# A change to a kernel

A Trainium2 kernel in raw Bass. Each change is traced through the code before it is run; then its result is given, and at the end why.

## The inputs

The reference program's inputs, by name, type and shape:

~~~text
L0_attn_h_t: float32 [1, 2048, 128]
L0_attn_W_DQ: float32 [128, 32]
L0_attn_b_DQ: float32 [32]
L0_attn_W_UQ: float32 [32, 1024]
L0_attn_b_UQ: float32 [1024]
L0_attn_W_DKV: float32 [128, 32]
L0_attn_b_DKV: float32 [32]
L0_attn_W_UK: float32 [32, 1024]
L0_attn_b_UK: float32 [1024]
L0_attn_W_UV: float32 [32, 1024]
L0_attn_b_UV: float32 [1024]
L0_attn_W_QR: float32 [32, 256]
L0_attn_b_QR: float32 [256]
L0_attn_W_KR: float32 [128, 32]
L0_attn_b_KR: float32 [32]
L0_attn_W_O: float32 [1024, 128]
L0_attn_b_O: float32 [128]
L0_ffn_gate_w: float32 [8, 128]
L0_ffn_down_w: float32 [8, 64, 128]
L0_ffn_down_b: float32 [8, 64]
L0_ffn_up_w: float32 [8, 128, 64]
L0_ffn_up_b: float32 [8, 128]
L1_attn_W_emb: float32 [2048, 128]
L1_attn_W_anchor: float32 [64, 64]
L1_attn_W_out: float32 [128, 1024]
L1_attn_b_out: float32 [128]
L1_ffn_w_gate: float32 [128, 8]
L1_ffn_w_g: float32 [8, 128, 176]
L1_ffn_w_u: float32 [8, 128, 176]
L1_ffn_w_d: float32 [8, 176, 128]
~~~

## The kernel

This version passes the check below. Parts that the changes do not touch are left out, as marked.

~~~python
from contextlib import ExitStack
import concourse.bass as bass
from concourse import mybir
ALU = mybir.AluOpType
ACT = mybir.ActivationFunctionType
AX = mybir.AxisListType
F32 = mybir.dt.float32
F32R = mybir.dt.float32r
U32 = mybir.dt.uint32
P = 128
BLK = 512
TPB = BLK // P
EPS = 1e-5
def build_kernel(nc, d, out):
    S, D = d["L0_attn_h_t"].shape[1:]
    NT = S // P
    NB = S // BLK
    C = d["L0_attn_W_DQ"].shape[1]
    H = d["L0_attn_W_QR"].shape[1] // C
    DK = d["L0_attn_W_UQ"].shape[1] // H
# ... lines 21 to 23 left out
    assert D == P and DK == P and NT == 16 and H == 8 and C == 32
    ctx = ExitStack()
    with ctx:
# ... lines 27 to 81 left out
        uq = sb("uq", [C1, H * DK])
        uk = sb("uk", [C1, H * DK])
        uv = sb("uv", [C1, H * DK])
        w_o = sb("w_o", [P, H, D])
        b_o = sb("b_o", [1, D])
        uqT = sb("uqT", [P, H, P])
        ukT = sb("ukT", [P, H, P])
        ukb = sb("ukb", [P, H])
        uvT = sb("uvT", [P, H, C1])
        qr_at = sb("qr_at", [P, H, P])
# ... lines 92 to 97 left out
        w_a_lo = sb("w_a_lo", [P, H1 * A], F32R)
        w_oT = sb("w_oT", [P, HP, D])
        w_v = sb("w_v", [P, H1, D])
        gate0T = sb("gate0T", [P, E])
        gate1_hi = sb("gate1_hi", [P, E], F32R)
        gate1_lo = sb("gate1_lo", [P, E], F32R)
        up_x = sb("up_x", [P, E // 2, D])
        hsum = sb("hsum", [P, NB + 1])
        sel = sb("sel", [P, E // 2, 2, BN])
        sel_dT = sb("sel_dT", [P, P])
        sel_uT = sb("sel_uT", [P, D])
        sel_b = sb("sel_b", [P, 1])
        top_w = sb("top_w", [P, 1])
        pooled = sb("pooled", [P, 1])
        hid0 = sb("hid0", [P, 2, BLK])
        bias0 = sb("bias0", [P, D])
        gb = sb("gb", [E, P])
        g8 = sb("g8", [1, 7, E])
        gi = sb("gi", [1, E], U32)
        g1 = sb("g1", [1, 8])
        nrm2 = sb("nrm2", [P, H1, A])
        attn = ctx.enter_context(ExitStack())
        def sb(name, shape, dt=F32, stack=attn):
            return stack.enter_context(nc.sbuf_tensor(name, shape, dt))
        SH, ONE0, ONE1 = 3 * C, 3 * C + 1, 3 * C + 3
        KBUF = 3
        rest = sb("rest", [P, 467])
        wa_hi = sb("wa_hi", [P, H, P], F32R)
        wa_lo = sb("wa_lo", [P, H, P], F32R)
        kcol = sb("kcol", [P, H])
        kcol_m = sb("kcol_m", [P, H])
        unit = sb("unit", [P, 8])
        kk = sb("kk", [P, S], F32R)
        key = sb("key", [P, KBUF, S], F32R)
        q_rows = sb("q_rows", [P, NB, BLK], F32R)
        q_cols = sb("q_cols", [P, NB, BLK], F32R)
        val = sb("val", [P, NT, C])
        proj = sb("proj", [P, H, D])
        ones_v = sb("ones_v", [P, C])
        mean_v = sb("mean_v", [P, 1])
        nmx = sb("nmx", [P, 2, TPB], F32R)
        E_SH, E_ONE, M_KEY, M_CQ, M_KK, B_CQ, B_CQM = range(7)
        ld_x = [sem(f"ld_x{b}") for b in range(NB)]
        ld_k, ld_p, ld_u, ld_q, ld_w = sem("ld_k"), sem("ld_p"), sem("ld_u"), sem("ld_q"), sem("ld_w")
        N_LD_K, N_LD_P, N_LD_U, N_LD_Q, N_LD_W = 3, 7, 4, 4, 5
        N_ONES, N_CONST = 16, 18
        s_const, s_zero, s_unit = sem("s_const"), sem("s_zero"), sem("s_unit")
        s_st, s_mv, s_ve, s_rstd, s_hn = sem("s_st"), sem("s_mv"), sem("s_ve"), sem("s_rstd"), sem("s_hn")
        s_hT_ps, s_hT = sem("s_hT_ps"), sem("s_hT")
        s_wT_ps, s_wT, s_place = sem("s_wT_ps"), sem("s_wT"), sem("s_place")
        s_a_ps, s_wah, s_wal, s_kb_ps, s_kb = sem("s_a_ps"), sem("s_wah"), sem("s_wal"), sem("s_kb_ps"), sem("s_kb")
        s_bkm = sem("s_bkm")
        s_kk_ps, s_cq_ps, s_val_ps = sem("s_kk_ps"), sem("s_cq_ps"), sem("s_val_ps")
        s_kkh, s_cqh, s_kk, s_cq, s_val, s_qcol = (sem(n) for n in ("s_kkh", "s_cqh", "s_kk", "s_cq", "s_val", "s_qcol"))
        s_g_ps, s_g, s_b_ps, s_gb, s_gbias = sem("s_g_ps"), sem("s_g"), sem("s_b_ps"), sem("s_gb"), sem("s_gbias")
        RING = NT
        CPB = NT // 2
        NBLK = H * NB
        NCHUNK = NBLK * CPB
# ... lines 157 to 163 stand in the diff
        prob = sb("prob", [P, RING, BLK])
        part = sb("part", [P, 2, NG, BLK])
        pair = sb("pair", [P, 2, BLK])
        den_sb = sb("den_sb", [P, BLK])
        den = sb("den", [P, 2, TPB])
        mx = sb("mx", [P, 2, TPB, 4])
        u_sb = sb("u_sb", [P, 2, BLK])
        rden = sb("rden", [P, 2, TPB])
        s_aside = sem("s_aside")
        s_kps, s_kh, s_key = sem("s_kps"), sem("s_kh"), sem("s_key")
        s_mps, s_mrd, s_sel = sem("s_mps"), sem("s_mrd"), sem("s_nmx")
        s_shift = sem("s_shift")
        s_sc, s_exp, s_pv, s_sum = sem("s_sc"), sem("s_exp"), sem("s_pv"), sem("s_sum")
        s_late, s_pair = sem("s_late"), sem("s_pair")
        def begun(n):
            return 4 if n == 0 else 5 * n + 4
        def paired(n):
            return 5 * n + 7
        s_join = sem("s_join")
        s_usb, s_ops, s_rden, s_acc = sem("s_usb"), sem("s_ops"), sem("s_rden"), sem("s_acc")
        s_ones, s_densb, s_dend = sem("s_ones"), sem("s_densb"), sem("s_dend")
        s_den_ps, DEN_PS0 = s_place, 1
        SUMS_AT, OUT_AT = 1, 6
        BANK, BEFORE, holds = {}, {}, {}
        def place_item(item, bank):
            BANK[item], BEFORE[item], holds[bank] = bank, holds.get(bank), item
        turn = 0
        for x in range(2 * LEAD):
            place_item(("rows", x), 3 + x % 4)
# ... lines 193 to 203 stand in the diff
                    todo.append(("sums", n - 2))
                if slot == OUT_AT and 2 <= n < NBLK - 1:
                    todo.append(("out", n - 2))
            for item in todo:
                place_item(item, 3 + turn % 4)
                turn += 1
        for item, bank in ((("sums", NBLK - 3), 4), (("out", NBLK - 3), 6), (("sums", NBLK - 2), 5), (("norm", 0), 3),
                           (("out", NBLK - 2), 5), (("sums", NBLK - 1), 6), (("norm", 1), 4), (("out", NBLK - 1), 5)):
            place_item(item, bank)
        attn.close()
        late = ctx.enter_context(ExitStack())
        def sb(name, shape, dt=F32):
            return late.enter_context(nc.sbuf_tensor(name, shape, dt))
        hT_hi = sb("hT_hi", [P, S], F32R)
        hT_lo = sb("hT_lo", [P, S], F32R)
        w_hi = [sb(f"w_hi{n}", [P, E * M1], F32R) for n in range(3)]
        with ExitStack() as over:
            w_lo = [over.enter_context(nc.sbuf_tensor(f"w_lo{n}", [P, E * M1], F32R)) for n in range(3)]
        w_raw = [sb(f"w_raw{n}", [P, E * M1]) for n in range(3)]
        cen = emb[:, :, :].rearrange("p (b t) d -> p b (t d)", b=2).rearrange("p b (h a) -> p b h a", a=A)
        prb_hT = hT[:, :, :].rearrange("p (b x) n -> p b (x n)", b=2).rearrange("p b (h a) -> p b h a", a=A)
        prb = [prb_hT[:, 0], prb_hT[:, 1], prb2[:, :, :]]
        nrm = [sb("nrm0", [P, H1, A]), hid0[:, :, :].rearrange("p x n -> p (x n)").rearrange("p (h a) -> p h a", a=A), nrm2]
        phalf = [t.rearrange("p (h a) -> p h a", a=A // 2)
                 for t in (sel[:, :, :, :].rearrange("p j k c -> p (j k c)"), up_x[:, :, :].rearrange("p j n -> p (j n)"))]
        tmax = sb("tmax", [P, 2, H1])
        tsum = sb("tsum", [P, 2, H1])
        trec = sb("trec", [P, 2, H1])
        yT, zz = w_out, w_oT
        asum = sb("asum", [P, 4, HP])
        apart = sb("apart", [P, HP, NT])
        top1 = sb("top1", [P, TPB, E])
        idx1 = sb("idx1", [P, TPB, E], U32)
        idf1 = sb("idf1", [P, 2, TPB, E])
        pd = sb("pd", [P, 2, 4, TPB])
        eq = sb("eq", [P, 4, TPB, E])
        gw = sb("gw", [P, NB, TPB, E])
        def layernorm(tag, wait_x, whole, by_scalar=NB, signals=None, first=0):
            names = ("st", "mv", "ve", "rstd", "hn", "ps", "hT", "lo") + (("nmr", "hns") if by_scalar < NB else ())
            s = signals or {n: sem(f"s_{tag}_{n}") for n in names}
            def normed(eng, b):
                if b < by_scalar:
                    eng.wait_ge(s["hn"], TPB * (first + b + 1))
                else:
                    eng.wait_ge(s["hns"], TPB * (b - by_scalar + 1))
            def on_vector_stats(dve, b):
                wait_x(dve, b)
                for i in range(TPB):
                    dve.bn_stats(stats[:, b % 2, i, :], X[:, TPB * b + i, :]).then_inc(s["st"], 1)
                if b >= 2:
                    dve.wait_ge(s["rstd"], first + b - 1)
                    if b - 2 >= by_scalar:
                        dve.wait_ge(s["nmr"], 2 * (b - 2 - by_scalar) + 1)
                for i in range(TPB):
                    dve.wait_ge(s["st"], TPB * (first + b) + i + 1)
                    dve.bn_aggr(mv[:, b % 2, i, :], stats[:, b % 2, i, :]).then_inc(s["mv"], 1)
            def on_gpsimd(pool, b):
                pool.wait_ge(s["mv"], TPB * (first + b + 1))
                if b >= 2:
                    normed(pool, b - 2)
                pool.tensor_scalar(vare[:, b % 2, :], mv[:, b % 2, :, 1], EPS, None, ALU.add).then_inc(s["ve"], 1)
                pool.wait_ge(s["ve"], first + b + 1)
                pool.tensor_tensor(rstd[:, b % 2, :], vare[:, b % 2, :], mhalf[:, :], ALU.pow).then_inc(s["rstd"], 1)
                if b >= by_scalar:
                    pool.tensor_scalar(nmr[:, b % 2, :], mv[:, b % 2, :, 0], -1.0, None, ALU.mult).then_inc(s["nmr"], 1)
                    pool.wait_ge(s["nmr"], 2 * (b - by_scalar) + 1)
                    pool.wait_ge(s["rstd"], first + b + 1)
                    pool.tensor_tensor(nmr[:, b % 2, :], nmr[:, b % 2, :], rstd[:, b % 2, :], ALU.mult).then_inc(s["nmr"], 1)
            def norm(eng, b):
                if b >= by_scalar:
                    eng.wait_ge(s["nmr"], 2 * (b - by_scalar + 1))
                else:
                    eng.wait_ge(s["rstd"], first + b + 1)
# ... lines 277 to 289 left out
            def on_scalar(act, b, bank):
                act.wait_ge(s["ps"], first + b + 1)
# ... lines 292 to 295 left out
            def on_vector_lo(dve, b, bank):
                cols = slice(b * BLK, (b + 1) * BLK)
                dve.wait_ge(s["hT"], first + b + 1)
# ... lines 299 to 332 left out
        def pieces(c):
            first, behind = c * P, (c + 1) * P
            return [(e, max(e * M1, first) - first, min((e + 1) * M1, behind) - first)
                    for e in range(E) if e * M1 < behind and (e + 1) * M1 > first]
# ... lines 337 to 342 left out
        GATE_STEPS, READ_SCORES, DIFF = 11, 2, 4
# ... lines 344 to 355 left out
        with nc.Block() as block:
            @block.sync
            def _(sp):
# ... lines 359 to 373 left out
                for r in (C, 3 * C):
                    sp.dma_start(qr_at[0:C, :, r:r + C], d["L0_attn_W_QR"].rearrange("c (h r) -> c h r", h=H)).then_inc(ld_q, 16)
                    sp.dma_start(qr_at[C:C1, :, r:r + C], d["L0_attn_b_QR"].rearrange("(a h r) -> a h r", a=1, h=H)).then_inc(ld_q, 16)
                load_heads(uv, "UV", ld_w)
                sp.dma_start(b_v[:, :], row("L0_attn_b_DKV").to_broadcast([P, C])).then_inc(ld_w, 16)
                sp.dma_start(w_o[:, :, :], d["L0_attn_W_O"].rearrange("(h k) n -> k h n", h=H)).then_inc(ld_w, 16)
# ... lines 380 to 444 left out
            def _(act):
# ... lines 446 to 465 left out
                def weights_T(j):
                    act.wait_ge(s_wT_ps, j + 1)
                    t_ps = ps[:, 4 + j, 0:H * C1].rearrange("p (h c) -> p h c", h=H)
                    if j == 0:
                        for x in range(3):
                            act.copy(uqT[:, :, x * C:(x + 1) * C], t_ps[:, :, 0:C])
                        act.copy(uqT[:, :, ONE0:ONE1], t_ps[:, :, C:C1].to_broadcast([P, H, 2])).then_inc(s_wT, 1)
# ... lines 473 to 482 left out
                def queries_hi(b, bank):
                    act.wait_ge(s_cq_ps, b + 1)
                    act.activation(q_rows[:, b, :], ps[:, bank, :], ACT.Identity, bias=unit[:, B_CQM:B_CQM + 1],
                                   scale=unit[:, M_CQ:M_CQ + 1]).then_inc(s_cqh, 1)
# ... lines 487 to 489 left out
                def folded():
                    for m in range(2):
                        act.wait_ge(s_g_ps, m + 1)
                        act.copy(proj[:, 4 * m:4 * (m + 1), :], ps[:, BANK["folded", m], :].rearrange("p (h n) -> p h n", h=4)).then_inc(s_g, 1)
                def keys_hi(e, bank):
                    h, b = e // NB, e % NB
                    if e == 4 * NB:
                        act.wait_ge(s_kb, 4)
                    act.wait_ge(s_kps, e + 1)
                    act.activation(key[:, h % KBUF, b * BLK:(b + 1) * BLK], ps[:, bank, :], ACT.Identity, bias=kcol_m[:, h:h + 1],
                                   scale=unit[:, M_KEY:M_KEY + 1]).then_inc(s_kh, 1)
                def sums(n):
                    act.wait_ge(s_pv, NW * (n + 1))
                    if n >= 2:
                        act.wait_ge(s_ops, n - 1)
                    act.copy(u_sb[:, n % 2, :].rearrange("r (i p) -> r i p", i=TPB),
                             ps[:, U, :].rearrange("r (p i) -> r i p", i=TPB)).then_inc(s_usb, 1)
                def sums_out(n):
                    act.wait_ge(s_ones, n + 1)
                    if n >= 1:
                        act.wait_ge(s_dend, 16 * NG * n)
                    if n < NBLK - 1:
                        act.copy(den_sb[:, 0:P], ps[:, BANK["sums", n], 0:P]).then_inc(s_densb, 1)
                    else:
                        act.copy(den_sb[:, :].rearrange("r (i p) -> r i p", i=TPB),
                                 ps[:, BANK["sums", n], :].rearrange("r (p i) -> r i p", i=TPB)).then_inc(s_densb, 1)
                def exponential(n, t):
                    g = NT * n + t
                    act.wait_ge(s_sc, g + 1)
                    if g >= RING and t == 0:
                        act.wait_ge(s_pv, NW * (n - 1) + 1)
                        act.wait_ge(s_sum, begun(n - 1))
                    elif g >= RING and t == 2 * NG:
                        act.wait_ge(s_pv, NW * n)
                        act.wait_ge(s_late, 16 * n)
                    elif g >= RING and t == 3 * NG:
                        act.wait_ge(s_pair, 2 * n)
                    act.activation(prob[:, g % RING, :], ps[:, g % 3, :], ACT.Exp, scale=SCALE).then_inc(s_exp, 1)
                rows_T(0)
                rows_T(1)
                act.wait_ge(s_bkm, 1)
                act.wait_ge(s_bkm, 2)
                latents_hi(0, 0)
                act.wait_ge(s_zero, 3)
                weights_T(0)
                weights_T(1)
                latents_hi(1, U)
                queries_hi(0, 3)
                rows_T(2)
                absorbed_hi(0)
                rows_T(3)
                act.wait_ge(s_kb, 2)
                keys_hi(0, 3)
                keys_hi(1, 5)
                weights_T(2)
                latents_hi(2, 0)
                latents_hi(3, 2)
                keys_hi(2, U)
                keys_hi(3, 0)
                act.wait_ge(s_b_ps, 2)
                act.copy(g_bias[:, :], ps[:, 1, 0:D]).then_inc(s_gbias, 1)
                absorbed_hi(1)
                queries_hi(1, 0)
                for n in range(NBLK):
                    for t in range(NT):
                        if t == 4 and n >= 1:
                            sums(n - 1)
                        if t == 2 * SUMS_AT + 2 and n >= 2:
# ... lines 558 to 567 stand in the diff
                        if n == NBLK - 1 and t == 10:
                            ln0_act(act, 0, 3)
                ln0_act(act, 1, 4)
                sums_out(NBLK - 1)
                sums(NBLK - 1)
                act.wait_ge(s_an_ps, 1)
                act.wait_ge(s_aside, NB + 1)
                act.copy(anchors2[0:A, 0:A], ps[0:A, 0, 0:A]).then_inc(s_an, 1)
                act.copy(anchors2[A:P, A:P], ps[0:A, 0, 0:A]).then_inc(s_an, 1)
                act.activation(gate0T[:, :], ps[:, 0, AT_GATE:AT_GATE + E], ACT.Copy, scale=1.0 / S).then_inc(s_an, 1)
                act.wait_ge(s_up_ps, 1)
                act.copy(up_x[:, :, :], ps[:, 7, :].rearrange("p (j n) -> p j n", j=E // 2)).then_inc(s_upx, 1)
                ln0_act(act, 2, 3)
                def anchors_hi(m):
                    act.wait_ge(s_wa_ps, m + 1)
                    act.copy(w_a_hi[:, m * BLK:(m + 1) * BLK], ps[:, 7 - 2 * m, :]).then_inc(s_wa2, 1)
                def values1(r):
                    act.wait_ge(s_wv_ps, r + 1)
                    act.copy(w_v[:, bass.ds(8 * (r // 2) + r % 2, 4, step=2), :],
                             ps[:, V_BANK[r], :].rearrange("p (h n) -> p h n", h=4)).then_inc(s_wv, 1)
                def hidden(b):
                    act.wait_ge(s_h0_ps, b + 1)
                    if b >= 2:
                        act.wait_ge(s_y0_ps, b - 1)
                    act.activation(hid0[:, b % 2, :], ps[:, 6 + b % 2, :], ACT.Gelu, bias=sel_b[:, :]).then_inc(s_h0, 1)
                for m in range(2):
                    act.wait_ge(s_wo_ps, m + 1)
                    act.copy(w_oT[:, 4 * m:4 * (m + 1), :], ps[:, 1 + m, :].rearrange("p (h n) -> p h n", h=4)).then_inc(s_wo, 1)
                anchors_hi(0)
                anchors_hi(1)
                act.wait_ge(s_gv, 2)
                act.activation(g8[:, EXPD, :], g8[:, TOP, :], ACT.Exp, bias=g1[:, 0:1], accum_out=g1[:, 1:2]).then_inc(s_ge, 1)
                act.activation(warm[:, :], ones_row[:, 0:1], ACT.Gelu)
                ln0_act(act, 3, 4)
                act.wait_ge(s_sd_ps, 1)
                act.copy(sel_dT[:, :], ps[:, 3, 0:P]).then_inc(s_sdT, 1)
                values1(0)
                act.wait_ge(s_gb_ps, 1)
                act.copy(gb[:, :], ps[0:E, 0, AT_GB:AT_GB + P]).then_inc(s_gbc, 1)
                act.wait_ge(s_selb, 1)
                hidden(0)
                act.wait_ge(s_tw, 1)
                act.activation(sel_uT[:, :], ps[:, 2, 0:D], ACT.Copy, scale=top_w[:, :]).then_inc(s_suT, 1)
                act.wait_ge(s_b0_ps, 1)
                act.copy(bias0[:, :], ps[:, 0, AT_BIAS:AT_BIAS + D]).then_inc(s_b0, 1)
                hidden(1)
                hidden(2)
                hidden(3)
                act.activation(warm[:, :], ones_row[:, 0:1], ACT.Exp)
                values1(1)
                ln1_act(act, 0, T1_BANK[0])
                ln1_norm(act, 1)
                values1(2)
                ln1_act(act, 1, T1_BANK[1])
                ln1_norm(act, 2)
                values1(3)
                ln1_act(act, 2, T1_BANK[2])
                for t in range(NT + LAG1):
                    if t == 1:
                        ln1_norm(act, 3)
# ... lines 628 to 700 left out
            def _(pool):
# ... lines 702 to 758 left out
                def spread_row(r, rows):
                    v = spread_f[r:r + rows, :, :]
# ... lines 761 to 774 left out
                def tiles(n, first, count):
                    at = (NT * n + first) % RING
                    return prob[:, at:at + count, :]
# ... lines 778 to 872 left out
            def _(dve):
# ... lines 874 to 890 left out
                def queries_lo(b, bank):
                    dve.wait_ge(s_cqh, b + 1)
                    dve.scalar_tensor_tensor(out=q_rows[:, b, :], in0=ps[:, bank, :], scalar=unit[:, B_CQ:B_CQ + 1],
                                             in1=q_rows[:, b, :].bitcast(F32), op0=ALU.add, op1=ALU.subtract).then_inc(s_cq, 1)
# ... lines 895 to 899 left out
                def keys_lo(e, bank):
                    h, b = e // NB, e % NB
                    part_of = key[:, h % KBUF, b * BLK:(b + 1) * BLK]
                    dve.wait_ge(s_kh, e + 1)
                    dve.scalar_tensor_tensor(out=part_of, in0=ps[:, bank, :], scalar=kcol[:, h:h + 1], in1=part_of.bitcast(F32),
                                             op0=ALU.add, op1=ALU.subtract).then_inc(s_key, 1)
                def chunk_max(lin):
                    n, c = lin // CPB, lin % CPB
                    if lin < LEAD:
                        at = 2 * (c // TPB)
                        dve.wait_ge(s_mps, 2 * lin + 2)
                        dve.tensor_reduce(mx[:, n % 2, c % TPB, at:at + 2], ps[:, BANK["rows", 2 * lin]:BANK["rows", 2 * lin] + 2, :], AX.X,
                                          ALU.max).then_inc(s_mrd, 2)
                        return
                    for j in range(2):
                        at = 2 * (c // TPB) + j
                        dve.wait_ge(s_mps, 2 * lin + j + 1)
                        dve.tensor_reduce(mx[:, n % 2, c % TPB, at:at + 1], ps[:, BANK["rows", 2 * lin + j], :], AX.X,
                                          ALU.max).then_inc(s_mrd, 1)
                def minus_max(n):
                    dve.wait_ge(s_mrd, 2 * CPB * (n + 1))
# ... lines 921 to 931 left out
                    dve.wait_ge(s_val_ps, 1)
                    dve.tensor_tensor(val[:, :, :], ps[:, U, :].rearrange("p (t c) -> p t c", c=C),
                                      b_v[:, :].unsqueeze(1).to_broadcast([P, NT, C]), ALU.add).then_inc(s_val, 1)
                def denominators(n):
                    if n < NBLK - 1:
                        dve.wait_ge(s_dend, 16 * NG * (n + 1))
                        dve.reciprocal(rden[:, n % 2, :], den[:, n % 2, :]).then_inc(s_rden, 1)
                    else:
                        dve.wait_ge(s_den_ps, DEN_PS0 + 1)
                        dve.reciprocal(rden[:, n % 2, :], ps[:, BANK["sums", n], 0:TPB]).then_inc(s_rden, 1)
                def accumulate(n):
                    k = n % NB
                    dve.wait_ge(s_ops, n + 1)
                    if n < NB:
                        dve.wait_ge(s_aside, k + 1)
                    dve.wait_ge(s_rden, n + 1)
                    for i in range(TPB):
                        xt = X[:, TPB * k + i, :]
                        last = dve.scalar_tensor_tensor(out=xt, in0=ps[:, BANK["out", n], i * P:(i + 1) * P], scalar=rden[:, n % 2, i:i + 1], in1=xt,
                                                        op0=ALU.mult, op1=ALU.add)
                    last.then_inc(s_acc, 1)
                dve.memset(qr_at[:, :, :], 0.0).then_inc(s_zero, 1)
                dve.memset(w_cq[:, SH:P], 0.0)
                dve.memset(uqT[:, :, :], 0.0).then_inc(s_zero, 1)
                dve.memset(ukT[:, :, :], 0.0).then_inc(s_zero, 1)
                norm_stats(0)
                norm_stats(1)
                norm(0)
                norm_stats(2)
                norm(1)
                norm_stats(3)
                norm(2)
                dve.wait_ge(s_bkm, 1)
                dve.wait_ge(s_bkm, 2)
                latents_lo(0, 0)
                norm(3)
                latents_lo(1, U)
                queries_lo(0, 3)
                absorbed_lo(0)
                key_biases(0, 6)
                keys_lo(0, 3)
                keys_lo(1, 5)
                latents_lo(2, 0)
                chunk_max(0)
                latents_lo(3, 2)
                chunk_max(1)
                keys_lo(2, U)
                keys_lo(3, 0)
                for lin in range(2, CPB):
                    chunk_max(lin)
                    if lin == 4:
                        dve.wait_ge(s_b_ps, 1)
                        dve.wait_ge(ld_w, 16 * N_LD_W)
                        dve.tensor_tensor(g_b[:, :], ps[0:1, 1, 0:D], b_o[:, :], ALU.add).then_inc(s_gb, 1)
                minus_max(0)
                queries_lo(1, 0)
                absorbed_lo(1)
                key_biases(1, 1)
                for lin in range(CPB, LEAD):
# ... lines 991 to 1006 stand in the diff
                            accumulate(n - 2)
                        if n == NBLK - 2 and slot == 7:
                            ln0_stats(dve, 0)
                        if n == NBLK - 1:
                            if slot == 0:
                                ln0_norm(dve, 0)
                            elif slot == 3:
                                denominators(n - 2)
                                accumulate(n - 2)
                                ln0_stats(dve, 1)
                            elif slot == 5:
                                ln0_norm(dve, 1)
                            elif slot == 7:
                                denominators(n - 1)
                                accumulate(n - 1)
                                ln0_stats(dve, 2)
                ln0_norm(dve, 2)
                denominators(NBLK - 1)
                accumulate(NBLK - 1)
                ln0_stats(dve, 3)
                dve.wait_ge(ln0["hT"], NB + 3)
                dve.tensor_reduce(hsum[:, NB:NB + 1], hsum[:, 0:NB - 1], AX.X, ALU.add).then_inc(s_pooled, 1)
                ln0_norm(dve, 3)
                dve.wait_ge(s_pool_ps, 1)
                dve.wait_ge(s_pooled, 1)
                dve.tensor_tensor(pooled[:, :], ps[:, 0, AT_POOL:AT_POOL + 1], hsum[:, NB:NB + 1], ALU.add).then_inc(s_pooled, 1)
                done = [0]
                def step(ins):
                    ins.then_inc(s_gv, 1)
                    done[0] += 1
                    dve.wait_ge(s_gv, done[0])
                logits = ps[0:1, 0, AT_LOGIT:AT_LOGIT + E]
                dve.wait_ge(s_lg, 1)
                step(dve.max(g8[:, TOP, :], logits))
                step(dve.tensor_scalar(g1[:, 0:1], g8[:, TOP, 0:1], -1.0, None, ALU.mult))
                step(dve.max_index(gi[:, :], g8[:, TOP, :], logits))
                step(dve.tensor_copy(g8[:, IDX, :], gi[:, :]))
                dve.tensor_tensor(g8[:, OH0:OH1 + 1, :], iota8[0:1, :].unsqueeze(1).to_broadcast([1, 2, E]),
                                  g8[:, IDX, 0:2].unsqueeze(2).to_broadcast([1, 2, E]), ALU.is_equal).then_inc(s_oh, 1)
                dve.wait_ge(s_oh_ps, 2)
                dve.tensor_tensor(sel[:, :, :, :].rearrange("p j k c -> p (j k) c"), half_eye[:, :].unsqueeze(1).to_broadcast([P, E, BN]),
                                  ps[:, 0, AT_OH:AT_OH + E].unsqueeze(2).to_broadcast([P, E, BN]), ALU.mult).then_inc(s_pick, 1)
                dve.wait_ge(s_ge, 1)
                step(dve.scalar_tensor_tensor(out=g1[:, 2:3], in0=g1[:, 1:2], scalar=1e-8, in1=g8[:, EXPD, 0:1], op0=ALU.mult, op1=ALU.add))
                step(dve.tensor_tensor(g1[:, 3:4], g1[:, 2:3], g8[:, EXPD, 1:2], ALU.add))
                step(dve.reciprocal(g1[:, 4:5], g1[:, 3:4]))
                step(dve.tensor_scalar(g1[:, 5:7], g8[:, EXPD, 0:2], g1[:, 4:5], None, ALU.mult))
                dve.wait_ge(s_oh, 1)
                step(dve.tensor_tensor(g8[:, CW0:CW1 + 1, :], g8[:, OH0:OH1 + 1, :], g1[:, 5:7].unsqueeze(2).to_broadcast([1, 2, E]), ALU.mult))
                step(dve.tensor_tensor(g8[:, IDX, :], g8[:, CW0, :], g8[:, CW1, :], ALU.add))
                dve.wait_ge(s_su_ps, 1)
                dve.tensor_copy(sel_b[:, :], ps[:, 2, D:D + 1]).then_inc(s_selb, 1)
                def anchors_lo(m):
                    cols = slice(m * BLK, (m + 1) * BLK)
                    dve.wait_ge(s_wa2, m + 1)
                    dve.tensor_tensor(w_a_lo[:, cols], ps[:, 7 - 2 * m, :], w_a_hi[:, cols].bitcast(F32), ALU.subtract).then_inc(s_wa_lo, 1)
                def stream0(b):
                    dve.wait_ge(s_y0_ps, b + 1)
                    dve.wait_ge(s_xb, b + 1)
# ... lines 1066 to 1130 left out
                def gate_top(b):
                    first = GATE_STEPS * b
# ... lines 1133 to 1137 left out
                    dve.wait_ge(s_d1, first + 1)
# ... lines 1139 to 1141 left out
                    dve.wait_ge(s_d1, first + READ_SCORES)
                    dve.tensor_copy(idf1[:, b % 2, :, :], idx1[:, :, :]).then_inc(s_d1, 1)
                    dve.tensor_tensor(pd[:, b % 2, 0, :], top1[:, :, 1], top1[:, :, 0], ALU.subtract).then_inc(s_d1, 1)
                def gate_weights(b):
                    first = GATE_STEPS * b
                    dve.wait_ge(s_d1, first + DIFF)
# ... lines 1148 to 1152 left out
                    dve.wait_ge(s_d1, first + 8)
# ... lines 1154 to 1156 left out
                    dve.wait_ge(s_d1, first + 10)
# ... lines 1158 to 1216 left out
            def _(pe):
# ... lines 1218 to 1222 left out
                def weights_T(j, w):
                    for h in range(H):
                        last = pe.transpose(ps[:, 4 + j, h * C1:(h + 1) * C1], w[:, h * DK:(h + 1) * DK], ident[0:C1, 0:C1])
                    last.then_inc(s_wT_ps, 1)
                def spin(count, bank):
                    for _ in range(count):
# ... lines 1229 to 1231 left out
                def queries(b, bank):
                    pe.matmul(ps[:, bank, :], w_cq[:, :], hT[:, b, :], start=True, stop=True).then_inc(s_cq_ps, 1)
# ... lines 1234 to 1246 left out
                def folded():
                    for h in range(H):
                        for j in range(NG):
                            last = pe.matmul(ps[C * j:C * (j + 1), BANK["folded", h // 4], (h % 4) * D:(h % 4 + 1) * D], uvT[:, h, 0:C],
# ... lines 1251 to 1253 left out
                def chunks_read(count):
                    pe.wait_ge(s_mrd, 2 * min(count, NCHUNK))
                def keys(e, bank):
                    h, b = e // NB, e % NB
                    cols = kk[:, b * BLK:(b + 1) * BLK]
                    pe.matmul(ps[:, bank, :], wa_hi[:, h, :], cols, start=True, stop=False)
                    pe.matmul(ps[:, bank, :], wa_lo[:, h, :], cols, start=False, stop=True).then_inc(s_kps, 1)
                def half_rows(lin, j):
                    n, c = lin // CPB, lin % CPB
                    h, k = n // NB, n % NB
                    i, half = c % TPB, c // TPB
                    if n % NB == 0 and i == 0 and j == 0:
                        pe.wait_ge(s_key, NB * h + 2 * (half + 1))
                    if h == 0 and c == 0 and j == 0:
                        pe.wait_ge(s_cq, k + 1)
                    c0 = (2 * half + j) * BLK
                    pe.matmul(ps[:, BANK["rows", 2 * lin + j], :], q_rows[:, k, i * P:(i + 1) * P], key[:, h % KBUF, c0:c0 + BLK],
                              start=True, stop=True).then_inc(s_mps, 1)
                def rows(lin):
                    half_rows(lin, 0)
                    half_rows(lin, 1)
# ... lines 1275 to 1282 left out
                def bank_read(item):
                    kind, x = BEFORE[item]
                    if kind == "rows":
                        pe.wait_ge(s_mrd, x + 1)
                    elif kind == "keys":
                        pe.wait_ge(s_key, x + 1)
                    elif kind == "queries":
                        pe.wait_ge(s_cq, x + 1)
                    elif kind == "folded":
                        pe.wait_ge(s_g, x + 1)
                    elif kind == "norm":
                        pe.wait_ge(ln0["hT"], NB + x + 1)
                    elif kind == "sums":
                        pe.wait_ge(s_densb, x + 1)
                    elif kind == "out":
                        pe.wait_ge(s_acc, x + 1)
                def output(n):
                    bank_read(("out", n))
# ... lines 1301 to 1303 left out
                    for i in range(TPB):
                        last = pe.matmul(ps[:, BANK["out", n], i * P:(i + 1) * P], u_sb[:, n % 2, i * P:(i + 1) * P], proj[:, n // NB, :],
# ... lines 1306 to 1320 left out
                def totals(n):
                    if n == 0:
                        pe.wait_ge(s_const, N_CONST)
                    bank_read(("sums", n))
                    pe.wait_ge(s_join, 16 * (n + 1))
                    parts = [fin[:, g, :] for g in range(2)]
                    for g, of in enumerate(parts):
                        for x in range(NG):
                            last = pe.matmul(ps[C * x:C * (x + 1), BANK["sums", n], 0:P], ones_v[:, :], of[:, x * P:(x + 1) * P],
                                             start=(g == 0), stop=(g == len(parts) - 1))
                    last.then_inc(s_ones, 1)
                def last_totals(g):
                    n = NBLK - 1
                    if g == 2:
                        bank_read(("sums", n))
                    pe.wait_ge(s_exp, NT * n + NG * (g + 1))
                    for x in range(NG):
                        last = pe.matmul(ps[C * x:C * (x + 1), BANK["sums", n], :], ones_v[:, :], prob[:, (NT * n + NG * g + x) % RING, :],
# ... lines 1339 to 1341 left out
                def first_totals():
                    n = NBLK - 1
                    pe.wait_ge(s_sum, begun(n))
                    for g in range(NG):
                        pe.matmul(ps[C * g:C * (g + 1), BANK["sums", n], :], ones_v[:, :], part[:, n % 2, g, :], start=False, stop=False)
                def last_denominators():
                    pe.wait_ge(s_densb, NBLK)
                    for i in range(TPB):
                        last = pe.matmul(ps[:, BANK["sums", NBLK - 1], i:i + 1], den_sb[:, i * P:(i + 1) * P], mean_v[:, :], start=True, stop=True)
# ... lines 1351 to 1364 left out
                queries(0, 3)
                rows_T(2)
                pe.wait_ge(s_wT, 2)
                pe.wait_ge(s_place, 1)
                pe.wait_ge(ld_q, 16 * N_LD_Q)
                absorbed(0)
                key_biases(0, 6)
                rows_T(3)
                pe.wait_ge(s_wal, 1)
                pe.wait_ge(s_kk, 1)
                pe.wait_ge(s_cq, 1)
                keys(0, 3)
                pe.wait_ge(s_kk, 2)
                keys(1, 5)
                pe.wait_ge(ld_w, 16 * N_LD_W)
                pe.wait_ge(s_kb, 1)
                weights_T(2, uv)
                pe.wait_ge(s_hT, 3)
                latents(2, 0)
                pe.wait_ge(s_hT, 4)
                latents(3, 2)
                rows(0)
                pe.wait_ge(s_wT, 3)
                rows(1)
                pe.wait_ge(s_kk, 3)
                keys(2, U)
                pe.wait_ge(s_kk, 4)
                keys(3, 0)
                chunks_read(1)
                rows(2)
                chunks_read(2)
                rows(3)
                for h in range(H):
                    last = pe.matmul(ps[0:1, 1, 0:D], uvT[:, h, C:C1], w_o[:, h, :], start=(h == 0), stop=(h == H - 1))
                last.then_inc(s_b_ps, 1)
                chunks_read(3)
                rows(4)
                chunks_read(4)
                rows(5)
                absorbed(1)
                chunks_read(5)
                rows(6)
                pe.wait_ge(s_gb, 1)
                key_biases(1, 1)
                pe.wait_ge(s_const, N_ONES)
                pe.matmul(ps[:, 1, 0:D], ones_row[:, :], g_b[:, :], start=True, stop=True).then_inc(s_b_ps, 1)
                chunks_read(6)
                rows(7)
                queries(1, 0)
                for t in range(2 * TPB):
                    values(t)
                chunks_read(7)
                rows(8)
                chunks_read(8)
                rows(9)
                for t in range(2 * TPB, 3 * TPB):
                    values(t)
                pe.wait_ge(s_kb, 3)
                pe.wait_ge(s_gbias, 1)
                pe.wait_ge(s_cq, 2)
# ... lines 1425 to 1445 stand in the diff
                            last.then_inc(s_val_ps, 1)
                        if slot == 5 and n == 0:
                            bank_read(("folded", 0))
                            bank_read(("folded", 1))
                            folded()
                        if slot == OUT_AT and 2 <= n < NBLK - 1:
                            output(n - 2)
                        if slot == 6:
                            weighted(n, 0)
                        if slot == 1 and n >= 1:
                            weighted(n - 1, 1)
                        if slot == SUMS_AT and n >= 2:
                            totals(n - 2)
                        if n == NBLK - 1:
                            if slot == 2:
                                output(n - 2)
                            elif slot == 4:
                                totals(n - 1)
                                bank_read(("norm", 0))
                                ln0_pe(pe, 0, 3)
                            elif slot == 7:
                                output(n - 1)
                                last_totals(2)
                                bank_read(("norm", 1))
                                ln0_pe(pe, 1, 4)
                                weigh(n, range(2 * NG, 3 * NG))
                                first_totals()
                last_totals(3)
                weigh(NBLK - 1, range(3 * NG, NT))
                pe.wait_ge(s_exp, NT * NBLK)
                pe.wait_ge(ld_l1a, 16 * N_LD_L1A)
                pe.wait_ge(ld_l0, 16 * N_LD_L0)
                last_denominators()
                output(NBLK - 1)
                pe.transpose(ps[0:A, 0, 0:A], anchor[:, :], ident[0:A, 0:A])
                pe.transpose(ps[:, 0, AT_GATE:AT_GATE + E], gate0[:, :], ident[0:E, 0:E]).then_inc(s_an_ps, 1)
                for j in range(E // 2):
                    last = pe.transpose(ps[:, 7, j * P:(j + 1) * P], up0[:, 2 * j:2 * (j + 1), :].rearrange("p e c -> p (e c)"), ident[:, :])
                last.then_inc(s_up_ps, 1)
                pe.wait_ge(ln0["hT"], NB + 1)
                ln0_pe(pe, 2, 3)
                for m in range(2):
                    for q in range(4):
                        hp = 4 * m + q
                        last = pe.transpose(ps[:, 1 + m, q * P:(q + 1) * P], w_out[:, hp * P:(hp + 1) * P], ident[:, :])
                    last.then_inc(s_wo_ps, 1)
                def anchor_weights(m):
                    if m == 0:
                        pe.wait_ge(s_upx, 1)
                    else:
                        pe.wait_ge(s_acc, NBLK)
                    for q in range(4):
                        last = pe.matmul(ps[:, 7 - 2 * m, q * P:(q + 1) * P], emb[:, 4 * m + q, :], anchors2[:, :], start=True, stop=True)
                    last.then_inc(s_wa_ps, 1)
                def value(r, q):
                    h = 8 * (r // 2) + 2 * q + r % 2
                    side = slice((h % 2) * A, (h % 2 + 1) * A)
                    return pe.matmul(ps[:, V_BANK[r], q * P:(q + 1) * P], emb[side, HP + h // 2, :], w_oT[side, h // 2, :], start=True, stop=True)
                def values1(r):
# ... lines 1505 to 1773 left out
def kernel(**inputs):
# ... lines 1775 to 1785 left out
    for i, (shape, dtype) in enumerate(_OUTS):
        dt = _mybir.dt.from_np(_np.dtype(dtype))
        outs.append(nc.dram_tensor(f"out_{i}_dram", shape, dt, kind="ExternalOutput").ap())
# ... lines 1789 to 1792 left out
~~~

## The check

Each version is built for the chip and then run in the instruction-level simulator with its race detector on. The run must end, and the outputs must be finite and agree with the reference within bounds. A version can fail by a data race, a semaphore race, a deadlock, NaN or inf, wrong values, a read of memory that it has not written, or a refusal by the build. The simulator fills memory that was never written with NaN and refuses most reads of bytes that still belong to an earlier tile. The race detector takes semaphore waits and drains, with what follows from them, as order. Queue order serves between TensorE's matmuls and transposes, except in the row-tile case below; on another engine it does not order a compute instruction's write after an earlier compute instruction's read, whatever the distance. It also counts as data races, when nothing orders them, two engines on one PSUM bank and 32-partition quadrant, reads included; two matmuls from different row tiles of one tiling mode into one bank and quadrant; and two Pool instructions in which different Q7 cores both read or both write the same 16 partitions, the cores being counted from each operand's start partition. A wait on an engine's compute instruction covers its earlier compute instructions. Most reads of SBUF or PSUM bytes last written under another tensor's name are refused, padding included.

## Change 1, to the kernel above

~~~diff
--- before.py
+++ after.py
@@ -157,7 +157,16 @@
         NG = P // C
         NW = NT // (2 * NG)
         LEAD = CPB + 2
-        KLEAD = NB
+        AHEAD = 2
+        KLEAD = NB + 1
+        def row_pairs(n, slot):
+            first = CPB * n + slot + LEAD + (min(slot // 2, AHEAD) if n == 0 else AHEAD)
+            count = 2 if n == 0 and slot in range(1, 2 * AHEAD, 2) else 1
+            return [lin for lin in range(first, first + count) if lin < NCHUNK]
+        def key_parts(n, slot):
+            if n == 0 and slot in (0, 4):
+                return [NB + slot // 4]
+            return [n + KLEAD] if slot == 0 and n + KLEAD < H * NB else []
         U = 7
         A_BANK = (4, 2)
         KB_AT = H * C1
@@ -193,11 +202,11 @@
         for n in range(NBLK):
             todo = []
             for slot in range(CPB):
-                lin = CPB * n + slot + LEAD
-                if lin < NCHUNK:
+                for lin in row_pairs(n, slot):
                     todo += [("rows", 2 * lin), ("rows", 2 * lin + 1)]
-                if slot == 0 and n + KLEAD < NBLK:
-                    todo += [("keys", n + KLEAD)] + ([("queries", n + 2)] if n < 2 else [])
+                todo += [("keys", e) for e in key_parts(n, slot)]
+                if slot == 0 and n < 2:
+                    todo.append(("queries", n + 2))
                 if slot == 5 and n == 0:
                     todo += [("folded", 0), ("folded", 1)]
                 if slot == SUMS_AT and 2 <= n < NBLK - 1:
@@ -558,10 +567,11 @@
                             sums_out(n - 2)
                         if t == 10 and n == NBLK - 1:
                             sums_out(n - 1)
-                        if t == 2 and n + KLEAD < H * NB:
-                            keys_hi(n + KLEAD, BANK["keys", n + KLEAD])
-                            if n < 2:
-                                queries_hi(n + 2, BANK["queries", n + 2])
+                        if t % 2 == 0 and t >= 2:
+                            for e in key_parts(n, t // 2 - 1):
+                                keys_hi(e, BANK["keys", e])
+                        if t == 2 and n < 2:
+                            queries_hi(n + 2, BANK["queries", n + 2])
                         if t == 12 and n == 0:
                             folded()
                         exponential(n, t)
@@ -991,16 +1001,18 @@
                     chunk_max(lin)
                 for n in range(NBLK):
                     for slot in range(CPB):
-                        lin = CPB * n + slot + LEAD
-                        if lin < NCHUNK:
+                        lins = row_pairs(n, slot)
+                        for lin in lins[:1]:
                             chunk_max(lin)
-                        if slot == 1 and n + KLEAD < H * NB:
-                            keys_lo(n + KLEAD, BANK["keys", n + KLEAD])
-                            if n < 2:
-                                queries_lo(n + 2, BANK["queries", n + 2])
+                        for e in key_parts(n, slot - 1):
+                            keys_lo(e, BANK["keys", e])
+                        if slot == 1 and n < 2:
+                            queries_lo(n + 2, BANK["queries", n + 2])
+                        for lin in lins[1:]:
+                            chunk_max(lin)
                         if slot == 2 and n == 0:
                             values()
-                        if slot == 5 and n < NBLK - 1:
+                        if slot == 5 - AHEAD and n < NBLK - 1:
                             minus_max(n + 1)
                         if slot == OUT_AT and 2 <= n < NBLK - 1:
                             denominators(n - 2)
@@ -1425,21 +1437,25 @@
                 pe.wait_ge(s_wal, 2)
                 for n in range(NBLK):
                     for slot in range(CPB):
-                        lin = CPB * n + slot + LEAD
+                        lins = row_pairs(n, slot)
                         scores(n, 2 * slot)
-                        if lin < NCHUNK:
+                        for lin in lins[:1]:
                             bank_read(("rows", 2 * lin))
                             half_rows(lin, 0)
                         scores(n, 2 * slot + 1)
-                        if lin < NCHUNK:
+                        for lin in lins[:1]:
                             bank_read(("rows", 2 * lin + 1))
                             half_rows(lin, 1)
-                        if slot == 0 and n + KLEAD < H * NB:
-                            bank_read(("keys", n + KLEAD))
-                            keys(n + KLEAD, BANK["keys", n + KLEAD])
-                            if n < 2:
-                                bank_read(("queries", n + 2))
-                                queries(n + 2, BANK["queries", n + 2])
+                        for lin in lins[1:]:
+                            for j in range(2):
+                                bank_read(("rows", 2 * lin + j))
+                                half_rows(lin, j)
+                        for e in key_parts(n, slot):
+                            bank_read(("keys", e))
+                            keys(e, BANK["keys", e])
+                        if slot == 0 and n < 2:
+                            bank_read(("queries", n + 2))
+                            queries(n + 2, BANK["queries", n + 2])
                         if slot == 1 and n == 0:
                             for t in range(3 * TPB, NT):
                                 last = values(t)
~~~

### Trace

**Step 1. Inventory.**
- Hunk 1: `KLEAD` 4→5, new `AHEAD = 2`, `row_pairs`, `key_parts`. These fix when score rows for the maxima and key parts are made.
- Hunk 2: the bank plan (`BANK`, `BEFORE`, banks 3 to 6) uses these functions; queries stay at slot 0, n<2.
- Hunk 3: ACT runs `keys_hi` at t = 2·slot+2 and `queries_hi` at t==2.
- Hunk 4: DVE order of `chunk_max`, `keys_lo`, `queries_lo`; `minus_max(n+1)` moves from slot 5 to 3 (`mx`, `nmx`).
- Hunk 5: PE order of `half_rows`, `keys`, `queries` and their `bank_read`.
- No buffer or semaphore is added.

**Step 2. Are all chunks made once and in order?** Constants: CPB=8, LEAD=10, NBLK=32, NCHUNK=256. For n=0, slots 0..7 give [10], [11,12], [13], [14,15], [16], [17], [18], [19]. n=1 slot 0 gives 8+10+2=20. n=30 slot 3 gives 255, and slot 4 gives 256, which is filtered. With 0..9 in the prelude, each chunk occurs once, ascending.

Keys: n=0 gives 4 (slot 0) and 5 (slot 4); n=1 gives 6; n=26 gives 31; n=27 gives 32, excluded. `key_parts(n, -1)` at DVE slot 0 is empty. ACT uses t=2 for slot 0 and t=10 for slot 4. All three engines take parts 4, 5, 6... in order, so counts `e + 1` match.

**Step 3. Does a row wait for a key part that PE makes later?** `pe.wait_ge(s_key, NB * h + 2 * (half + 1))`. Chunk 32 runs at n=2 slot 4 and needs 6; part 5 was issued at n=0 slot 4. Chunk 36 runs at n=3 slot 0, needs 8; part 7 was issued at n=2 slot 0. For head h the tight case is chunk 32h+4 at n=4h-1 slot 0, needing part 4h+3 from n=4h-2. With the old lead of 4, part 4h+3 would be issued in that same slot after the rows; KLEAD=5 removes this. For h=7, chunk 228 at n=27 needs part 31 from n=26.

**Step 4. Queries.** `pe.wait_ge(s_cq, k + 1)`: chunk 16 now runs at n=0 slot 4 and needs 3; query 2 goes out at slot 0 and DVE finishes it at slot 1. Chunk 24 runs at n=1 slot 4, needing 4, with query 3 from n=1 slot 0. Neither waits on later PE work.

**Step 5. Bank plan at n=0.** The prelude ends with rows 16..19 on banks 3..6. Then:
- slot 0: r20 b3, r21 b4, keys4 b5, queries2 b6
- slot 1: r22 b3, r23 b4, r24 b5, r25 b6
- slot 2: r26 b3, r27 b4
- slot 3: r28 b5, r29 b6, r30 b3, r31 b4
- slot 4: r32 b5, r33 b6, keys5 b3
- slot 5: r34 b4, r35 b5, folded0 b6, folded1 b3
- slot 6: r36 b4, r37 b5
- slot 7: r38 b6, r39 b3

PE issue order is the same as plan order: both halves of the first chunk, then the extra chunk, then keys, queries, folded.

**Step 6. Can the doubled slot deadlock?** At slot 1, r24 waits for `s_key` 5. DVE does `chunk_max(11)` (r22 and r23, already issued), then `keys_lo(4)`, `queries_lo(2)`, and only then `chunk_max(12)`. ACT reaches `keys_hi(4)` and `queries_hi(2)` after exponentials 0 and 1, whose scores came in slot 0. Had DVE taken chunk 12 before `keys_lo`, it would have formed a cycle; `for lin in lins[1:]` after the key work avoids it. Slot 3: r28 follows r24 (chunk 12), r30 follows r26 (chunk 13), which DVE reads before `values()`; that one needs only slot 1's `s_val_ps`.

**Step 7. Key 5 and the folded banks.** keys5 waits for r30, read by chunk 15 in DVE slot 3. folded1 waits for `s_key` 6; DVE does `chunk_max(17)` (r34, r35 issued), then `keys_lo(5)`. ACT does `keys_hi(5)` at t=10, after exponentials 8 and 9 from slot 4. Its `folded()` stands at t=12, later. r38 waits for `s_g` 1; ACT needs only exponentials 10 and 11, scored in slot 5. The chain advances.

**Step 8. Middle trip.** n=1: r40 b4, r41 b5, keys6 b6, queries3 b3, r42 b4, r43 b5, r44 b6. r44 at slot 2 waits for `s_key` 7; DVE slot 1 delivers after r43. For n=2..26 there are 19 items per block, at the same slots as before for keys, sums and out. The bank of out(n-2) from slot 6 returns as the second half at the next slot 0, waiting for an accumulate standing at DVE slot 6.

**Step 9. Tail.** Items: 25+18+25·19+3·18+10 = 582; the old plan gives 20+18+26·19+2·18+14 = 582. The last are r508 b4, r509 b5, r510 b6, r511 b3, out28 b4. sums29 on b4 waits for `s_acc` 29, which DVE gives at n=30 slot 6. out29 b6 follows r510, sums30 b5 follows r509, norm0 b3 follows r511. sums31 b6 follows out29, whose accumulate stands at DVE n=31 slot 3, before PE slot 7. No wait points forward.

**Step 10. Is `minus_max` too early?** It waits for `s_mrd` 16(n+2) at block n. At n=0 slot 3 DVE has read chunk 15, since `lins[1:]` precedes it. At n≥1 slot 3, the chunk is 8n+15. At n=30 it is 255. Exact fit each time.

**Step 11. Overwriting `mx`.** Chunk 8n+16 writes `mx[:, n % 2]` at slot 4, which `minus_max(n)` read. DVE queue order does not cover this. `chunk_max` waits on `s_mps` of a matmul issued after `scores(n, 8)`, and scores of block n need the shift derived from `minus_max(n)`. The lines of `scores` and of the shift waits are left out; the printed dataflow gives that order, since the shift must reach `q_cols` before block n is scored. For `nmx`, `minus_max(n+1)` follows rows 8n+15 issued within block n, hence after shift n-1 was consumed. The same chain puts scores(n-3) before the rewrite of its `q_cols` shift row.

**Step 12. Key ring of 3.** Part 12 (head 3, buffer 0) is made at n=7; head 0 was last scored in block 3. ACT writes after `s_kps`, and that wait covers earlier PE reads. Part 31 at n=26 replaces head 4, ended at block 19. kcol: part 16 keeps its `s_kb` 4 wait at n=11. Both halves of `wa` are waited for (`s_wal` 2) before the loop.

**Step 13. Operands and PSUM.** No new operand form appears. A bank's next writer waits for its last reader; ACT and DVE on a key bank are separated by `s_kh`, on a query bank by `s_cqh`.

**Step 14. Weighing.** No fault was found. The riskiest new access is r24 in the bank of keys4, closed by `pe.wait_ge(s_key, x + 1)` and by DVE's placing of chunk 12; next comes the earlier write of `mx`, whose closing waits are partly in unprinted lines. The forecast is a pass.

Verdict before the run: it passes the check (chance of passing: 88 in 100).

### Result

The version passed the check. It also gave the right result on a Trainium2 chip.

## Why change 1 passed

A near version deadlocked:

~~~text
DeadlockException: Deadlock detected!
simulate(): machine quiescent with 65 timeline(s) still parked — deadlock:
  core 0 I-2643: parked on SemWait { wait: SyncWait { sync_type: semaphore, id: 137, ant_name: Some("s_cq"), wait_mode: sem_ge_imm, wait_value: Some(3), wait_reg: None }, receive_overhead_ns: 35 }
  core 0 I-3849: parked on SemWait { wait: SyncWait { sync_type: semaphore, id: 149, ant_name: Some("s_mps"), wait_mode: sem_ge_imm, wait_value: Some(25), wait_reg: None }, receive_overhead_ns: 7 }
[cut]
~~~

From that version to this one:

~~~diff
--- before.py
+++ after.py
@@ -1002,5 +1002,6 @@
                 for n in range(NBLK):
                     for slot in range(CPB):
-                        for lin in row_pairs(n, slot):
+                        lins = row_pairs(n, slot)
+                        for lin in lins[:1]:
                             chunk_max(lin)
                         for e in key_parts(n, slot - 1):
@@ -1008,4 +1009,6 @@
                         if slot == 1 and n < 2:
                             queries_lo(n + 2, BANK["queries", n + 2])
+                        for lin in lins[1:]:
+                            chunk_max(lin)
                         if slot == 2 and n == 0:
                             values()
~~~

The easiest break is slot 1 of n=0, where `row_pairs` gives chunks 11 and 12. Halves 22 and 23 take banks 3 and 4; half 24 takes bank 5 after key part 4, and half 25 takes bank 6 after query block 2. So `bank_read` makes TensorE wait for `s_key` 5 and then `s_cq` 3. VectorE raises these in `keys_lo(4)` and `queries_lo(2)`. The passing version runs `for lin in lins[:1]:`, then both of those, and only then `for lin in lins[1:]:`.

The near version ran every `chunk_max` of `row_pairs` first. `chunk_max(12)` waits for `s_mps` 2·12+0+1 = 25, the increment of half 24, which cannot be issued before `s_key` reaches 5. That is a cycle. The message shows the `s_mps` 25 wait, and a wait for `s_cq` 3, the increment of `queries_lo(2)` standing behind it. It names no engine, and its `s_key` wait, if listed, is cut; the instruction that holds the `s_cq` wait it gives only as I-2643, without its engine or line. TensorE reaches half 25's wait only after half 24's wait for `s_key` 5, so an unprinted reader's is the likelier.

The rule comes from the code: VectorE, a strict FIFO queue by the Trainium skill's PSUM page, must not wait for a matmul whose bank is freed only by its own later work. Changing only the order of those lines gave a passing run, also right on the chip.

The trace in hindsight. Step 6 decided it: it named the cycle through chunk 12 ahead of `keys_lo` and the line `for lin in lins[1:]` that avoids it, which the near version's run bears out. Recounted and found right: the chunk lists, part 4h+3 at n=4h-2, the n=0 banks (25 items), both totals of 582, the tail banks, and the exact fit 16(n+2) of `minus_max`. Step 11 rested on left-out lines of `scores` and the shift waits for the reuse of `mx`, `nmx` and `q_cols`; the passing check settles that the race detector finds those accesses ordered, without showing by which line.

To carry over. When a change lets one slot issue extra matmuls into a rotating set of PSUM banks, find the earlier item in each extra matmul's bank, and check that the engine that frees it does so before it waits for that matmul's own result.
